# A change to a kernel

A Trainium2 kernel in Tile for eight cores. Each change is traced through the code before it is run; then its result is given, and at the end why.

## The inputs

From the reference program:

~~~python
kernel_name = 'mk_prb_d2_jaxref_r8_1bbb47'
~~~

The reference program's inputs, by name, type and shape, before any split over the cores:

~~~text
L0_attn_x: bfloat16 [2, 1024, 256]
L0_attn_Wq: bfloat16 [256, 256]
L0_attn_bq: bfloat16 [256]
L0_attn_Wk: bfloat16 [256, 64]
L0_attn_bk: bfloat16 [64]
L0_attn_Wv: bfloat16 [256, 64]
L0_attn_bv: bfloat16 [64]
L0_attn_Wo: bfloat16 [256, 256]
L0_attn_bo: bfloat16 [256]
L0_ffn_w_gating: bfloat16 [2, 256, 1024]
L0_ffn_w_linear: bfloat16 [1024, 256]
L1_attn_wq: bfloat16 [256, 256]
L1_attn_wk: bfloat16 [256, 256]
L1_attn_wv: bfloat16 [256, 256]
L1_attn_wo: bfloat16 [256, 256]
L1_attn_inv_freq: bfloat16 [8]
L1_ffn_w_gate_up: bfloat16 [2048, 256]
L1_ffn_w_proj: bfloat16 [256, 1024]
~~~

## The kernel

This version passes the check below.

~~~python
import math
import ml_dtypes
import numpy as np
import concourse.bass as bass
from concourse import mybir
BF = mybir.dt.bfloat16
F32 = mybir.dt.float32
I32 = mybir.dt.int32
I16 = mybir.dt.int16
ALU = mybir.AluOpType
ACTF = mybir.ActivationFunctionType
AX = mybir.AxisListType
ALLC = ("core_a", "core_b", "hbm")
SHIFTROW = -56.0
BIG = 1024.0
NPAIR = 9
def input_shard_spec():
    return {
        "L0_attn_x": ("core_a", None, None),
        "L0_ffn_w_gating": (None, None, ALLC),
        "L0_ffn_w_linear": (ALLC, None),
        "L1_ffn_w_gate_up": (ALLC, None),
        "L1_ffn_w_proj": (None, ALLC),
        "L1_attn_wq": (ALLC, None),
        "L1_attn_wk": (ALLC, None),
        "L1_attn_wv": (ALLC, None),
        "L1_attn_wo": (ALLC, None),
    }
def _pair_block(j, i):
    return j - i if i <= j else i - j - 1
def _tables():
    inv = 1.0 / (10000.0 ** (np.arange(0, 8, 2, dtype=np.float32) / np.float32(8)))
    pos = np.arange(1024, dtype=np.float32)
    fr = np.outer(pos, inv.astype(np.float32)).astype(np.float32)
    cos = np.repeat(np.cos(fr), 2, axis=-1).astype(np.float32)
    sin = np.repeat(np.sin(fr), 2, axis=-1).astype(np.float32)
    sin[:, 0::2] *= -1.0
    tab = np.zeros((4, 128, NPAIR, 18), np.float32)
    for j in range(4):
        for i in range(NPAIR):
            b = _pair_block(j, i)
            tab[j, :, i, 0:8] = cos[b * 128:(b + 1) * 128]
            tab[j, :, i, 8:16] = sin[b * 128:(b + 1) * 128]
            tab[j, :, i, 16] = 1.0 if i <= j else 0.0
            tab[j, :, i, 17] = 0.0 if i <= j else 1.0
    return tab
def kernel(tc, ins, outs):
    nc = tc.nc
    out = outs[0]
    tab_d = nc.inline_tensor(_tables(), name="c_tab")
    k_idx = np.arange(128)
    cst = np.zeros((128, 256), np.float32)
    cst[:, 0:128] = np.eye(128)
    cst[:, 128:256] = (k_idx[:, None] <= k_idx[None, :]).astype(np.float32)
    cst_d = nc.inline_tensor(cst.astype(ml_dtypes.bfloat16), name="c_cst")
    slot = np.arange(128) % 8
    onehot = (slot[None, :] == np.arange(8)[:, None]).astype(np.float32)
    msk = np.zeros((128, 640), np.float32)
    for j in range(4):
        msk[32 * j:32 * j + 8, 0:128] = onehot
        msk[32 * j:32 * j + 8, 128:640] = np.tile(-BIG * (1.0 - onehot), (1, 4))
    msk_d = nc.inline_tensor(msk.astype(ml_dtypes.bfloat16), name="c_msk")
    wo_scr = nc.dram_tensor("wo_scr", [256, 256], BF)
    qkv_scr = [nc.dram_tensor("qkv_scr%d" % w, [256, 256], BF) for w in range(3)]
    pid_s = nc.sync.partition_id() % 4
    pid_a = nc.scalar.partition_id() % 4
    pid_g = nc.gpsimd.partition_id() % 4
    pid_v = nc.vector.partition_id() % 4
    def ind(pj, i):
        return (pj * (-1) + (i + 7)) >> 3
    def block(pj, i):
        if i == 0:
            return pj
        if i >= 4:
            return pj * (-1) + (i - 1)
        t = ind(pj, i)
        return (pj + (-i)) + t * (pj * (-2) + (2 * i - 1))
    from contextlib import ExitStack
    with ExitStack() as es:
        sb = es.enter_context(tc.tile_pool(name="sb", bufs=1))
        wk_pool = es.enter_context(tc.tile_pool(name="wk", bufs=2))
        pP = es.enter_context(tc.tile_pool(name="pP", bufs=10))
        ps = es.enter_context(tc.tile_pool(name="ps", bufs=1, space=bass.MemoryType.PSUM))
        ET = mybir.EngineType
        es.enter_context(tc.manual_schedule(engines={ET.PE, ET.Activation, ET.DVE, ET.Pool}))
        def st_tile(shape, dt=F32, name="st"):
            return ps.tile(shape, dt, tag="st", bufs=3, name=name)
        def mm_tile(shape, dt=F32, name="mm"):
            return ps.tile(shape, dt, tag="mm", bufs=1, name=name)
        V = nc.vector
        S = nc.scalar
        G = nc.gpsimd
        PE = nc.tensor
        xs = sb.tile([128, NPAIR, 256], BF, name="xs")
        xin = ins["L0_attn_x"]
        def load_x(eng, pj, i):
            b = block(pj, i)
            if not isinstance(b, int):
                b = b.with_bounds(min_val=0, max_val=7)
            eng.dma_start(out=xs[:, i, :], in_=xin[0, bass.ds(b * 128, 128), :])
        tab = sb.tile([128, NPAIR, 18], F32, name="tab")
        cstt = sb.tile([128, 256], BF, name="cstt")
        wkv = sb.tile([128, 2, 128], BF, name="wkv")
        wq = sb.tile([128, 2, 256], BF, name="wq")
        brow = sb.tile([128, 640], BF, name="brow")
        wo = sb.tile([128, 2, 256], BF, name="wo")
        raw0 = sb.tile([128, 768], BF, name="raw0")
        raw1 = sb.tile([128, 768], BF, name="raw1")
        raw2 = sb.tile([128, 256], BF, name="raw2")
        epst = sb.tile([128, 1], F32, name="epst")
        V.memset(epst[:], 1e-5)
        dum = sb.tile([128, 4], F32, name="dum")
        S.activation(dum[:, 0:1], epst[:], ACTF.Sqrt)
        mhalf = sb.tile([128, 4], F32, name="mhalf")
        kpad = sb.tile([128, NPAIR, 8, 32], BF, name="kpad")
        S.memzero(kpad[:, 1:8].rearrange("p a b d -> p (a b d)"))
        V.memset(brow[:], 0.0)
        WQE = nc.gpsimd
        WQE.dma_start(out=cstt[:], in_=cst_d[:, :])
        WQE.dma_start(out=wkv[:, :, 0:64], in_=ins["L0_attn_Wk"].rearrange("(c p) n -> p c n", p=128))
        WQE.dma_start(out=wkv[:, :, 64:128], in_=ins["L0_attn_Wv"].rearrange("(c p) n -> p c n", p=128))
        WQE.dma_start(out=wq[:], in_=ins["L0_attn_Wq"].rearrange("(c p) n -> p c n", p=128))
        bias = lambda nm, o, n: nc.sync.dma_start(out=brow[0:1, o:o + n], in_=ins[nm][:].unsqueeze(0))
        load_x(nc.sync, pid_s, 0)
        load_x(nc.scalar, pid_a, 8)
        nc.gpsimd.dma_start(out=tab[:], in_=tab_d[bass.ds(pid_g, 1), :, :, :].rearrange("a p t c -> (a p) t c"))
        load_x(nc.scalar, pid_a, 5)
        load_x(nc.sync, pid_s, 4)
        bias("L0_attn_bk", 0, 64)
        bias("L0_attn_bv", 64, 64)
        bias("L0_attn_bq", 128, 256)
        load_x(nc.sync, pid_s, 6)
        load_x(nc.sync, pid_s, 7)
        load_x(nc.gpsimd, pid_g, 1)
        load_x(nc.gpsimd, pid_g, 2)
        load_x(nc.sync, pid_s, 3)
        r0 = raw0[:, 0:512].rearrange("p (g c n) -> p g c n", g=2, c=2)
        for g in range(2):
            G.dma_start(out=r0[:, g], in_=ins["L0_ffn_w_gating"][g].rearrange("(c p) n -> p c n", p=128))
        G.dma_start(out=raw0[:, 512:768], in_=ins["L0_ffn_w_linear"][:, :])
        nc.sync.dma_start(out=raw1[:, 0:512].rearrange("p (c n) -> p c n", c=2), in_=ins["L1_ffn_w_gate_up"].rearrange("(c p) n -> p c n", p=128))
        nc.sync.dma_start(out=raw1[:, 512:768].rearrange("p (c n) -> p c n", c=2), in_=ins["L1_ffn_w_proj"].rearrange("(c p) n -> p c n", p=128))
        for w, nm in enumerate(("L1_attn_wq", "L1_attn_wk", "L1_attn_wv", "L1_attn_wo")):
            nc.sync.dma_start(out=raw2[32 * w:32 * w + 32, :], in_=ins[nm][:, :])
        nc.sync.dma_start(out=wo[:], in_=ins["L0_attn_Wo"].rearrange("(c p) n -> p c n", p=128))
        nc.sync.dma_start(out=brow[0:1, 384:640], in_=ins["L0_attn_bo"][:].unsqueeze(0))
        mskt = sb.tile([128, 640], BF, name="mskt")
        nc.sync.dma_start(out=mskt[:], in_=msk_d[:, :])
        ident = cstt[:, 0:128]
        tri = cstt[:, 128:256]
        ones = sb.tile([128, 128], BF, name="ones")
        V.memset(ones[:], 0.0)
        V.memset(ones[0:1, :], 1.0)
        zrow = sb.tile([1, 512], BF, name="zrow")
        V.memset(zrow[:], 0.0)
        onec = sb.tile([128, 1], BF, name="onec")
        V.memset(onec[:], 1.0)
        qpad = sb.tile([128, 2, 8, 4, 32], BF, name="qpad")
        V.memset(kpad[:, 0::8], 0.0)
        G.memset(mhalf[:], -0.5)
        V.memset(qpad[:].rearrange("p a b c d -> p (a b c d)"), 0.0)
        V.memset(qpad[:, :, :, :, 8], SHIFTROW)
        V.memset(kpad[:, 0::8, :, 8], 1.0)
        V.memset(kpad[:, 1:8, :, 8], 1.0)
        mv = sb.tile([128, NPAIR, 2], F32, name="mv")
        rstd = sb.tile([128, NPAIR], F32, name="rstd")
        nmr = sb.tile([128, NPAIR], F32, name="nmr")
        xn = sb.tile([128, NPAIR, 256], BF, name="xn")
        xnT = sb.tile([128, NPAIR, 2, 128], BF, name="xnT")
        qT = sb.tile([128, 2, 2, 4, 128], BF, name="qT")
        kT = sb.tile([128, NPAIR, 2, 128], BF, name="kT")
        vab = sb.tile([128, NPAIR, 8, 18], BF, name="vab")
        qsel = sb.tile([128, 3, 2, 4, 128], BF, name="qsel")
        mA = tab[:, :, 16:17]
        mB = tab[:, :, 17:18]
        def stats(t):
            st6 = wk_pool.tile([128, 6], F32, tag="st6", bufs=4, name="st6")
            V.bn_stats(st6[:], xs[:, t, :])
            V.bn_aggr(mv[:, t, :], st6[:])
        def pool_rsqrt(dst, var, n, add):
            a = wk_pool.tile([128, n], F32, tag="nwa", name="nwa")
            G.tensor_scalar(out=a[:], in0=var, scalar1=1.0, scalar2=add, op0=ALU.mult, op1=ALU.add)
            G.tensor_tensor(out=dst, in0=a[:], in1=mhalf[:, 0:n], op=ALU.pow)
        def xnorm(eng, t, dst=None):
            eng.tensor_scalar(out=xn[:, t, :] if dst is None else dst, in0=xs[:, t, :], scalar1=mv[:, t, 0:1], scalar2=rstd[:, t:t + 1], op0=ALU.subtract, op1=ALU.mult)
        def swap_rope(src, tabs, dst, shape, tagp):
            t1 = wk_pool.tile([128] + shape, F32, tag=tagp + "1", name="t1")
            t2 = wk_pool.tile([128] + shape, F32, tag=tagp + "2", name="t2")
            V.tensor_tensor(out=t1[:], in0=src, in1=tabs(0, 8, 1), op=ALU.mult)
            ix = (slice(None),) * len(shape)
            for e in range(2):
                V.tensor_tensor(out=t2[ix + (slice(e, None, 2),)], in0=src[ix + (slice(1 - e, None, 2),)], in1=tabs(8 + e, 16, 2), op=ALU.mult)
            V.tensor_tensor(out=dst, in0=t1[:], in1=t2[:], op=ALU.add)
        def kv_mm(pk, a, t):
            for kc in range(2):
                PE.matmul(pk[:, a, 0:128], lhsT=xnT[:, t, kc, :], rhs=wkv[:, kc, :], start=(kc == 0), stop=False)
            PE.matmul(pk[:, a, 0:128], lhsT=ones[:], rhs=brow[:, 0:128], start=False, stop=True)
        def sl(t0, T, step):
            return slice(t0, t0 + (T - 1) * step + 1, step)
        def k_side(pk, t0, T, step):
            ts = sl(t0, T, step)
            kv = pk[:, 0:T, 0:64].rearrange("p t (h d) -> p t h d", d=8)
            swap_rope(kv, lambda a, b, st: tab[:, ts, a:b:st].unsqueeze(2).to_broadcast([128, T, 8, (b - a + st - 1) // st]), kpad[:, ts, :, 0:8], [T, 8, 8], "rk%d" % T)
        def v_side(pk, t0, T, step, halves):
            ts = sl(t0, T, step)
            vv = pk[:, 0:T, 64:128].rearrange("p t (h d) -> p t h d", d=8)
            if "A" in halves:
                V.tensor_tensor(out=vab[:, ts, :, 0:8], in0=vv, in1=mA[:, ts].unsqueeze(2).to_broadcast([128, T, 8, 8]), op=ALU.mult)
            if "B" in halves:
                V.tensor_tensor(out=vab[:, ts, :, 9:17], in0=vv, in1=mB[:, ts].unsqueeze(2).to_broadcast([128, T, 8, 8]), op=ALU.mult)
        def k_tr(ptk, a, t):
            for s in range(2):
                PE.transpose(ptk[:, a, s, :], kpad[:, t, 4 * s:4 * s + 4, :].rearrange("p j d -> p (j d)"), ident)
        def e4m3(src, dst, n, minexp, tagp, bufs=2):
            e = wk_pool.tile([128, n], BF, tag=tagp + "e", bufs=bufs, name="e")
            V.tensor_scalar(out=e[:].bitcast(I16), in0=src.bitcast(I16), scalar1=0x7F80, scalar2=None, op0=ALU.bitwise_and)
            V.tensor_scalar(out=e[:], in0=e[:], scalar1=float(2.0 ** minexp), scalar2=1.5 * 2.0 ** 4, op0=ALU.max, op1=ALU.mult)
            t = wk_pool.tile([128, n], BF, tag=tagp + "t", bufs=bufs, name="t")
            V.tensor_tensor(out=t[:], in0=src, in1=e[:], op=ALU.add)
            V.tensor_tensor(out=dst, in0=t[:], in1=e[:], op=ALU.subtract)
        pay0 = sb.tile([128, 768], BF, name="pay0")
        pay1 = sb.tile([128, 1024], BF, name="pay1")
        gat0 = sb.tile([128, 8, 768], BF, name="gat0")
        gat1 = sb.tile([128, 8, 1024], BF, name="gat1")
        def weights0_a():
            e = sb.tile([128, 768], BF, name="w8e")
            V.tensor_scalar(out=e[:].bitcast(I16), in0=raw0[:].bitcast(I16), scalar1=0x7F80, scalar2=None, op0=ALU.bitwise_and)
            V.tensor_scalar(out=e[:], in0=e[:], scalar1=float(2.0 ** -6), scalar2=1.5 * 2.0 ** 4, op0=ALU.max, op1=ALU.mult)
            w0[0] = e
        def weights0_b():
            e = w0[0]
            t = sb.tile([128, 768], BF, name="w8t")
            G.tensor_tensor(out=t[:], in0=raw0[:], in1=e[:], op=ALU.add)
            G.tensor_tensor(out=pay0[:], in0=t[:], in1=e[:], op=ALU.subtract)
            G.tensor_scalar(out=pay0[:, 512:768], in0=pay0[:, 512:768], scalar1=0.5, scalar2=1.0, op0=ALU.mult, op1=ALU.mult)
        own = (0, 8)
        for t in own:
            stats(t)
            S.activation(rstd[:, t:t + 1], mv[:, t, 1:2], ACTF.Sqrt, bias=epst[:])
        pt2 = mm_tile([128, 2, 2, 128], BF, name="pt2")
        for a, t in enumerate(own):
            V.reciprocal(rstd[:, t:t + 1], rstd[:, t:t + 1])
            xnorm(V, t)
            for c in range(2):
                PE.transpose(pt2[:, a, c, :], xn[:, t, c * 128:(c + 1) * 128], ident)
        V.tensor_copy(out=xnT[:, 0], in_=pt2[:, 0])
        S.copy(out=xnT[:, 8], in_=pt2[:, 1])
        S.activation(dum[:, 1:2], epst[:], ACTF.Exp)
        stats(4)
        stats(5)
        wqp = wq[:].rearrange("p c (s j g d) -> p c s g j d", s=2, j=4, g=4)
        bqp = brow[:, 128:384].rearrange("p (s j g d) -> p s g j d", s=2, j=4, g=4)
        pa = st_tile([128, 2, 512], F32, name="pa")
        def q_mm(c):
            for s in range(2):
                o = pa[:, c, 128 * s:128 * s + 128].rearrange("p (g j d) -> p g j d", g=4, j=4)
                for kc in range(2):
                    PE.matmul(o, lhsT=xnT[:, own[c], kc, :], rhs=wqp[:, kc, s], start=(kc == 0), stop=False)
                PE.matmul(o, lhsT=ones[:], rhs=bqp[:, s], start=False, stop=True)
        def kv_own(c):
            for kc in range(2):
                PE.matmul(pa[:, c, 256:384], lhsT=xnT[:, own[c], kc, :], rhs=wkv[:, kc, :], start=(kc == 0), stop=False)
            PE.matmul(pa[:, c, 256:384], lhsT=ones[:], rhs=brow[:, 0:128], start=False, stop=True)
        def q_rope(c, s0, n):
            swap_rope(pa[:, c, 128 * s0:128 * s0 + 128 * n].rearrange("p (x d) -> p x d", d=8), lambda a, b, st: tab[:, own[c], a:b:st].unsqueeze(1).to_broadcast([128, 16 * n, (b - a + st - 1) // st]),
                      qpad[:, c, 4 * s0:4 * s0 + 4 * n, :, 0:8].rearrange("p x j d -> p (x j) d"), [16 * n, 8], "rq%d" % n)
        def k_own(c):
            kv = pa[:, c, 256:320].rearrange("p (h d) -> p h d", d=8)
            swap_rope(kv, lambda x, y, st: tab[:, own[c], x:y:st].unsqueeze(1).to_broadcast([128, 8, (y - x + st - 1) // st]), kpad[:, own[c], :, 0:8], [8, 8], "rko")
        def v_own(c):
            V.tensor_tensor(out=vab[:, own[c], :, 9 * c:9 * c + 8], in0=pa[:, c, 320:384].rearrange("p (h d) -> p h d", d=8), in1=(mB if c else mA)[:, own[c]].unsqueeze(1).to_broadcast([128, 8, 8]), op=ALU.mult)
        def q_tr(ptq, c, s0, n):
            for x in range(4 * s0, 4 * s0 + 4 * n):
                PE.transpose(ptq[:, x, :], qpad[:, c, x].rearrange("p j d -> p (j d)"), ident)
        kv_own(0)
        q_mm(0)
        kv_own(1)
        q_mm(1)
        k_own(0)
        ptk0 = ps.tile([128, 2, 2, 128], BF, tag="acc", name="ptk0")
        k_tr(ptk0, 0, 0)
        q_rope(0, 0, 1)
        ptq0 = mm_tile([128, 8, 128], BF, name="ptq0")
        q_tr(ptq0, 0, 0, 1)
        S.copy(out=kT[:, 0], in_=ptk0[:, 0])
        S.copy(out=qT[:, 0, 0], in_=ptq0[:, 0:4])
        q_rope(0, 1, 1)
        stats(6)
        stats(7)
        pool_rsqrt(rstd[:, 4:8], mv[:, 4:8, 1], 4, 1e-5)
        G.tensor_copy(out=vab[:, :, :, 8], in_=mA.to_broadcast([128, NPAIR, 8]))
        G.tensor_copy(out=vab[:, :, :, 17], in_=mB.to_broadcast([128, NPAIR, 8]))
        w0 = {}
        def own8a():
            q_tr(ptq0, 0, 1, 1)
            V.tensor_copy(out=qT[:, 0, 1], in_=ptq0[:, 4:8])
            k_own(1)
            q_rope(1, 0, 2)
        def own8b():
            k_tr(ptk0, 1, 8)
            ptq1 = mm_tile([128, 8, 128], BF, name="ptq1")
            q_tr(ptq1, 1, 0, 2)
            weights0_a()
            V.tensor_copy(out=kT[:, 8], in_=ptk0[:, 1])
            V.tensor_copy(out=qT[:, 1].rearrange("p s g n -> p (s g) n"), in_=ptq1[:])
            for t in (4, 5):
                xnorm(V, t)
        def xn67():
            for t in (6, 7):
                xnorm(V, t)
            v_own(0)
            v_own(1)
        def q_select():
            for i in (1, 2, 3):
                ci = ind(pid_v, i).with_bounds(min_val=0, max_val=1)
                V.tensor_copy(out=qsel[:, i - 1].rearrange("p s g n -> p (s g n)"), in_=qT[:, bass.ds(ci, 1)].rearrange("p c s g n -> p (c s g n)"))
        oN = sb.tile([128, 2, 256], BF, name="oN")
        oT = sb.tile([128, 2, 256], BF, name="oT")
        last_pair = 3
        accs = {}
        def s_exp(m, s, i):
            sps = [st_tile([128, 2, 512], name="sp") for _ in range(2)]
            for j in range(4):
                if i == 0:
                    q_op = qT[32 * j:32 * j + 9, 0, s]
                elif i >= 4:
                    q_op = qT[32 * j:32 * j + 9, 1, s]
                else:
                    q_op = qsel[32 * j:32 * j + 9, i - 1, s]
                PE.matmul(sps[j // 2][:, j % 2, :], lhsT=kT[32 * j:32 * j + 9, i, s, :], rhs=q_op.rearrange("p g n -> p (g n)"), start=True, stop=True)
            Ps = []
            for jj in range(2):
                P = pP.tile([128, 2, 4, 128], BF, tag="P", name="P")
                S.activation(P[:].rearrange("p a g n -> p (a g n)"), sps[jj][:].rearrange("p a n -> p (a n)"), ACTF.Exp, scale=1.0 / math.sqrt(8.0))
                Ps.append(P)
            return Ps
        def mask(P, eng):
            eng.tensor_tensor(out=P[:].rearrange("p a g n -> p (a g) n"), in0=P[:].rearrange("p a g n -> p (a g) n"), in1=tri.unsqueeze(1).to_broadcast([128, 8, 128]), op=ALU.mult)
        def acc_init(s):
            accs[s] = ps.tile([128, 16, 18], F32, tag="acc", name="acc%d" % s)
            PE.matmul(accs[s][:].rearrange("p a b -> p (a b)"), lhsT=zrow[:, 0:128], rhs=zrow[:, 0:288], start=True, stop=False, skip_group_check=True)
        def pv(s, i, jj, P):
            lo, hi = (0, 9) if i == 0 else ((9, 18) if i >= 4 else (0, 18))
            for a in range(2):
                j = jj * 2 + a
                for g in range(4):
                    PE.matmul(accs[s][:, j * 4 + g, lo:hi], lhsT=P[:, a, g, :], rhs=vab[:, i, s * 4 + j, lo:hi], start=False, stop=(i == last_pair), skip_group_check=True)
        def attn_out(s):
            av = accs[s][:].rearrange("p h (c e) -> p h c e", c=2)
            rec = wk_pool.tile([128, 16, 2], F32, tag="rec", name="rec")
            V.reciprocal(rec[:], av[:, :, :, 8])
            for c in range(2):
                V.tensor_tensor(out=oN[:, c, 128 * s:128 * s + 128].rearrange("p (h d) -> p h d", d=8), in0=av[:, :, c, 0:8], in1=rec[:, :, c:c + 1].to_broadcast([128, 16, 8]), op=ALU.mult)
        def attn_tr(s, tile_fn):
            pto = tile_fn([128, 2, 128], BF, name="pto")
            for c in range(2):
                PE.transpose(pto[:, c, :], oN[:, c, 128 * s:128 * s + 128], ident)
            V.tensor_copy(out=oT[:, s, :], in_=pto[:].rearrange("p c n -> p (c n)"))
        ob = {}
        def others_tr(t0, T):
            p = mm_tile([128, T, 2, 128], BF, name="pt2b")
            for a in range(T):
                for c in range(2):
                    PE.transpose(p[:, a, c, :], xn[:, t0 + a, c * 128:(c + 1) * 128], ident)
            V.tensor_copy(out=xnT[:, t0:t0 + T], in_=p[:])
        def others_mm(t0, T):
            pk = mm_tile([128, 4, 128], F32, name="pk")
            for a in range(T):
                kv_mm(pk, a, t0 + a)
            k_side(pk, t0, T, 1)
            v_side(pk, t0, T, 1, "AB" if t0 < 4 else "B")
        def others_kt(t0, T):
            ptk = mm_tile([128, T, 2, 128], BF, name="ptk")
            for a in range(T):
                k_tr(ptk, a, t0 + a)
            V.tensor_copy(out=kT[:, t0:t0 + T], in_=ptk[:])
        def others_late():
            for t in (1, 2, 3):
                stats(t)
            pool_rsqrt(rstd[:, 1:4], mv[:, 1:4, 1], 3, 1e-5)
        def others_xn():
            for t in (1, 2, 3):
                xnorm(V, t)
        hold = []
        def weights1():
            w3 = raw1[:].rearrange("p (g n) -> p g n", n=64)
            sc = sb.tile([128, 12], F32, name="sc")
            V.tensor_reduce(out=sc[:], in_=w3, axis=AX.X, op=ALU.add, apply_absolute_value=True)
            scb = sb.tile([128, 12], BF, name="scb")
            V.tensor_scalar(out=scb[:], in0=sc[:], scalar1=1.0 / 64.0, scalar2=1e-8, op0=ALU.mult, op1=ALU.max)
            hold.append(scb)
            rsc = sb.tile([128, 12], F32, name="rsc")
            V.reciprocal(rsc[:], scb[:])
            wn = sb.tile([128, 12, 64], F32, name="wn")
            G.tensor_tensor(out=wn[:], in0=w3, in1=rsc[:].unsqueeze(2).to_broadcast([128, 12, 64]), op=ALU.mult)
            hold.append(wn)
        def weights1_b():
            wn, scb = hold[1], hold[0]
            wa = sb.tile([128, 12, 64], BF, name="wa")
            wb = sb.tile([128, 12, 64], BF, name="wb")
            V.tensor_scalar(out=wa[:], in0=wn[:], scalar1=0.501953125, scalar2=None, op0=ALU.is_gt)
            V.tensor_scalar(out=wb[:], in0=wn[:], scalar1=-0.501953125, scalar2=None, op0=ALU.is_lt)
            G.tensor_tensor(out=wa[:], in0=wa[:], in1=wb[:], op=ALU.subtract)
            what = sb.tile([128, 12, 64], BF, name="what")
            G.tensor_tensor(out=what[:], in0=wa[:], in1=scb[:].unsqueeze(2).to_broadcast([128, 12, 64]), op=ALU.mult)
            hold.append(what)
        def weights1_t():
            whf = hold[2][:].rearrange("p g n -> p (g n)")
            pt = mm_tile([128, 8, 128], BF, name="pt")
            for hb in range(2):
                for kc in range(2):
                    PE.transpose(pt[:, hb * 2 + kc, :], whf[:, hb * 256 + kc * 128:hb * 256 + kc * 128 + 128], ident)
            for dc in range(2):
                PE.transpose(pt[:, 4 + dc, :], whf[:, 512 + dc * 128:512 + dc * 128 + 128], ident)
            for kc in range(2):
                PE.transpose(pt[:, 6 + kc, :], raw2[:, kc * 128:kc * 128 + 128], ident)
            V.tensor_copy(out=pay1[:], in_=pt[:].rearrange("p a b -> p (a b)"))
        def gather0():
            with tc.collective(replica_groups=[list(range(8))], shared_outs=[gat0[:]], sems=1) as cc:
                (ra,) = cc.sems
                ia = cc.remote_dma_broadcast_einops(gat0[:], pay0[:], remote_sem=ra, repeat="R p f -> S p R f")
                cc.wait_inc(ra, ia, acquire=[gat0[:]])
        def gather1():
            with tc.collective(replica_groups=[list(range(8))], shared_outs=[gat1[:]], sems=1) as cc:
                (rb,) = cc.sems
                ib = cc.remote_dma_broadcast_einops(gat1[:], pay1[:], remote_sem=rb, repeat="R p f -> S p R f")
                cc.wait_inc(rb, ib, acquire=[gat1[:]])
        wg = gat0[:, :, 0:512].rearrange("p r (g c n) -> p r g c n", g=2, c=2)
        wlin = gat0[:, :, 512:768]
        wgu = gat1[:, :, 0:512].rearrange("p r (h c n) -> p r h c n", h=2, c=2)
        wpr = gat1[:, :, 512:768]
        wat = gat1[:, :, 768:1024].rearrange("p r (c w n) -> p r c w n", c=2, w=4)
        wat2 = sb.tile([128, 2, 4, 256], BF, name="wat2")
        woT = sb.tile([128, 16, 256], BF, name="woT")
        def l1_weights():
            for kc in range(2):
                G.tensor_copy(out=wat2[:, kc].rearrange("p w (r n) -> p w r n", r=8), in_=wat[:, :, kc].rearrange("p r w n -> p w r n"))
            nc.sync.dma_start(out=wo_scr[:, :].rearrange("(c p) n -> p c n", p=128), in_=wat2[:, :, 3, :])
            for j in range(4):
                nc.sync.dma_start(out=woT[32 * j:32 * j + 16], in_=wo_scr[:, :].rearrange("(h d) o -> d h o", d=16))
        xq = sb.tile([128, 2, 256], BF, name="xq")
        xqT = sb.tile([128, 2, 256], BF, name="xqT")
        actq = sb.tile([128, 8, 256], BF, name="actq")
        ffi = []
        def ffn0_in():
            xf = wk_pool.tile([128, 2, 256], F32, tag="xf", bufs=1, name="xf")
            for c, t in enumerate(own):
                xnorm(G, t, xf[:, c])
            ffi.append(xf)
        def ffn0_in_b():
            xf = ffi[0]
            e = wk_pool.tile([128, 2, 256], F32, tag="xe", bufs=1, name="xe")
            V.tensor_scalar(out=e[:].bitcast(I32), in0=xf[:].bitcast(I32), scalar1=0x7F800000, scalar2=None, op0=ALU.bitwise_and)
            V.tensor_scalar(out=e[:], in0=e[:], scalar1=2.0 ** -6, scalar2=1.5 * 2.0 ** 20, op0=ALU.max, op1=ALU.mult)
            G.tensor_tensor(out=xf[:], in0=xf[:], in1=e[:], op=ALU.add)
            G.tensor_tensor(out=xq[:], in0=xf[:], in1=e[:], op=ALU.subtract)
        def ffn0_in_t():
            ptx = mm_tile([128, 2, 2, 128], BF, name="ptx")
            for c in range(2):
                for kc in range(2):
                    PE.transpose(ptx[:, kc, c, :], xq[:, c, kc * 128:(kc + 1) * 128], ident)
            V.tensor_copy(out=xqT[:], in_=ptx[:].rearrange("p k c n -> p k (c n)"))
        gu0 = {}
        def ffn0_mm(h2, gu):
            pg = mm_tile([128, 2, 256], F32, name="pg")
            for a in range(2):
                hb = h2 * 2 + a
                for kc in range(2):
                    PE.matmul(pg[:, a, :], lhsT=wg[:, hb, gu, kc, :], rhs=xqT[:, kc, :], start=(kc == 0), stop=(kc == 1))
            dst = wk_pool.tile([128, 2, 256], BF, tag="gu%d" % gu, name="gu")
            gu0[(h2, gu)] = dst
            V.tensor_copy(out=dst[:], in_=pg[:])
        def ffn0_tanh(h2):
            gb = gu0[(h2, 0)]
            w1 = wk_pool.tile([128, 2, 256], BF, tag="w1", name="w1")
            G.tensor_tensor(out=w1[:], in0=gb[:], in1=gb[:], op=ALU.mult)
            G.tensor_scalar(out=w1[:], in0=w1[:], scalar1=0.044715, scalar2=1.0, op0=ALU.mult, op1=ALU.add)
            G.tensor_tensor(out=w1[:], in0=w1[:], in1=gb[:], op=ALU.mult)
            gu0[(h2, 3)] = w1
        def ffn0_tanh2(h2):
            th = wk_pool.tile([128, 2, 256], F32, tag="th", name="th")
            S.activation(th[:], gu0[(h2, 3)][:], ACTF.Tanh, scale=math.sqrt(2.0 / math.pi))
            gu0[(h2, 2)] = th
        def ffn0_act(h2):
            gb, ub, th = (gu0[(h2, x)] for x in range(3))
            g2 = wk_pool.tile([128, 2, 256], BF, tag="g2", name="g2")
            V.scalar_tensor_tensor(out=g2[:], in0=th[:], scalar=1.0, in1=gb[:], op0=ALU.add, op1=ALU.mult)
            V.tensor_tensor(out=g2[:], in0=g2[:], in1=ub[:], op=ALU.mult)
            e4m3(g2[:].rearrange("p a n -> p (a n)"), actq[:, 2 * h2:2 * h2 + 2, :].rearrange("p a n -> p (a n)"), 512, -5.0, "a8")
        xw = {}
        def px_w(h2):
            if h2 == 0:
                xw[0] = mm_tile([128, 2, 256], F32, name="px")
            px = xw[0]
            for c in range(2):
                for hb in (2 * h2, 2 * h2 + 1):
                    PE.matmul(px[:, c, :], lhsT=actq[:, hb, c * 128:(c + 1) * 128], rhs=wlin[:, hb, :], start=(hb == 0 and c == 0), stop=False, skip_group_check=True)
        def px_o(s):
            px = xw[0]
            for c in range(2):
                PE.matmul(px[:, c, :], lhsT=oT[:, s, c * 128:(c + 1) * 128], rhs=wo[:, s, :], start=False, stop=(s == 1), skip_group_check=True)
                if s == 0:
                    PE.matmul(px[:, c, :], lhsT=ones[:], rhs=brow[:, 384:640], start=False, stop=False, skip_group_check=True)
        dg = {}
        dgpv = lambda m, jj: pv(seq[m][0], seq[m][1], jj, dg[m][jj])
        hooks = {
            0: [own8a],
            1: [own8b, weights0_b, gather0, lambda: others_tr(4, 2)],
            2: [xn67, lambda: others_mm(4, 2), lambda: others_kt(4, 2), lambda: others_tr(6, 2), lambda: acc_init(0), lambda: mask(dg[0][0], G)],
            3: [lambda: others_mm(6, 2), lambda: others_kt(6, 2), lambda: mask(dg[0][1], V), others_late, lambda: mask(dg[2][0], G)],
            4: [lambda: mask(dg[2][1], V), others_xn, lambda: mask(dg[1][0], G)],
            5: [lambda: dgpv(0, 0), lambda: dgpv(0, 1), lambda: others_tr(1, 3), lambda: mask(dg[1][1], G), q_select],
            6: [lambda: others_mm(1, 3), lambda: dgpv(2, 0), lambda: dgpv(2, 1), ffn0_in],
            7: [lambda: others_kt(1, 3), ffn0_in_b],
            8: [ffn0_in_t, lambda: ffn0_mm(0, 0), lambda: mask(dg[3][0], V), lambda: ffn0_tanh(0)],
            9: [lambda: ffn0_mm(0, 1), lambda: ffn0_tanh2(0), lambda: mask(dg[3][1], V), weights1],
            10: [lambda: ffn0_mm(1, 0), lambda: ffn0_tanh(1), lambda: ffn0_act(0)],
            11: [lambda: attn_out(0), lambda: ffn0_mm(1, 1), lambda: ffn0_tanh2(1), weights1_b],
            12: [lambda: acc_init(1), lambda: ffn0_mm(2, 0), lambda: ffn0_tanh(2), lambda: ffn0_act(1)],
            13: [lambda: dgpv(1, 0), lambda: dgpv(1, 1), lambda: ffn0_mm(2, 1), lambda: ffn0_tanh2(2)],
            14: [lambda: dgpv(3, 0), lambda: dgpv(3, 1), lambda: ffn0_mm(3, 0), lambda: ffn0_tanh(3), lambda: ffn0_act(2)],
            15: [lambda: ffn0_mm(3, 1), lambda: ffn0_tanh2(3), weights1_t, gather1],
            16: [lambda: attn_tr(0, mm_tile), lambda: ffn0_act(3), lambda: px_w(0), lambda: px_w(1)],
            17: [lambda: px_w(2), lambda: px_o(0), l1_weights],
        }
        pre = {}
        seq = [(0, 0), (1, 0), (0, 8), (1, 8)]
        seq += [(s, i) for s in range(2) for i in (4, 5, 6, 7, 1, 2, 3)]
        pend = []
        for m, (s, i) in enumerate(seq):
            for fn in pre.get(m, ()):
                fn()
            Ps = s_exp(m, s, i)
            if m < 4:
                dg[m] = Ps
            else:
                pend += [(s, i, jj, Ps[jj]) for jj in range(2)]
            while len(pend) > (2 if m != 11 else 2):
                if pend[0][0] == 1 and 1 not in accs:
                    break
                pv(*pend.pop(0))
            for fn in hooks.get(m, ()):
                fn()
        for p in pend:
            pv(*p)
        attn_out(1)
        px_w(3)
        attn_tr(1, st_tile)
        px_o(1)
        px = xw[0]
        x1 = sb.tile([128, 2, 256], F32, name="x1")
        mv1 = sb.tile([128, 2, 2], F32, name="mv1")
        for c in range(2):
            V.tensor_tensor(out=x1[:, c, :], in0=px[:, c, :], in1=xs[:, 8 * c, :], op=ALU.add)
        sts = [wk_pool.tile([128, 6], F32, tag="st6", bufs=4, name="st6b") for _ in range(2)]
        for c in range(2):
            V.bn_stats(sts[c][:], x1[:, c, :])
        for c in range(2):
            V.bn_aggr(mv1[:, c, :], sts[c][:])
        rs1 = sb.tile([128, 2], F32, name="rs1")
        pool_rsqrt(rs1[:], mv1[:, :, 1], 2, 1e-5)
        xb = sb.tile([128, 2, 256], BF, name="xb")
        pt3 = mm_tile([128, 2, 2, 128], BF, name="pt3")
        for c in range(2):
            V.tensor_scalar(out=xb[:, c, :], in0=x1[:, c, :], scalar1=mv1[:, c, 0:1], scalar2=rs1[:, c:c + 1], op0=ALU.subtract, op1=ALU.mult)
            for kc in range(2):
                PE.transpose(pt3[:, kc, c, :], xb[:, c, kc * 128:(kc + 1) * 128], ident)
        xbT = sb.tile([128, 2, 256], BF, name="xbT")
        V.tensor_copy(out=xbT[:, 0], in_=pt3[:, 0].rearrange("p c n -> p (c n)"))
        S.copy(out=xbT[:, 1], in_=pt3[:, 1].rearrange("p c n -> p (c n)"))
        q2 = sb.tile([128, 3, 16, 64], BF, name="q2")
        qkvT = sb.tile([128, 3, 2, 256], BF, name="qkvT")
        qeng = {1: nc.sync, 0: nc.sync, 2: nc.gpsimd}
        for w in (1, 0, 2):
            pw = st_tile([128, 2, 256], F32, name="pw")
            for b in range(2):
                for kc in range(2):
                    PE.matmul(pw[:, b, :], lhsT=wat2[:, kc, w, 128 * b:128 * b + 128], rhs=xbT[:, kc, :], start=(kc == 0), stop=(kc == 1))
            if w == 1:
                S.copy(out=qkvT[:, w], in_=pw[:])
            else:
                V.tensor_copy(out=qkvT[:, w], in_=pw[:])
            qeng[w].dma_start(out=qkv_scr[w].rearrange("(b p) t -> p b t", p=128), in_=qkvT[:, w])
        for w in (1, 0, 2):
            for j in range(4):
                (nc.gpsimd if w == 2 or j == 3 else nc.sync).dma_start(out=q2[32 * j:32 * j + 16, w], in_=qkv_scr[w][:, 64 * j:64 * j + 64].rearrange("(h d) t -> d h t", d=16))
        hT = sb.tile([128, 8, 256], BF, name="hT")
        h2T = sb.tile([128, 8, 256], BF, name="h2T")
        for u in range(4):
            pg = st_tile([128, 2, 2, 256], F32, name="pg1")
            for x in range(2):
                b = 2 * u + x
                for gu in range(2):
                    for kc in range(2):
                        PE.matmul(pg[:, gu, x, :], lhsT=wgu[:, gu * 4 + b // 2, b % 2, kc, :], rhs=xbT[:, kc, :], start=(kc == 0), stop=(kc == 1))
            th = wk_pool.tile([128, 2, 256], F32, tag="th", name="th1")
            S.activation(th[:], pg[:, 0], ACTF.Tanh, scale=0.5)
            gg = wk_pool.tile([128, 2, 256], F32, tag="xf", bufs=1, name="gg1")
            V.scalar_tensor_tensor(out=gg[:], in0=th[:], scalar=1.0, in1=pg[:, 0], op0=ALU.add, op1=ALU.mult)
            V.tensor_tensor(out=hT[:, 2 * u:2 * u + 2, :], in0=gg[:], in1=pg[:, 1], op=ALU.mult)
        for u in range(4):
            S.activation(h2T[:, 2 * u:2 * u + 2, :], hT[:, 2 * u:2 * u + 2, :], ACTF.Square)
        vg = sb.tile([128, 32, 17], BF, name="vg")
        V.memset(vg[:, :, 16:17], 1.0)
        def lane(w, j, a, rows):
            return q2[32 * j:32 * j + rows, w].rearrange("p h t -> p (h t)")[:, a::8]
        def s1(ah):
            tiles = [st_tile([128, 2, 4, 128], name="sp1") for _ in range(2)]
            for j in range(4):
                PE.matmul(tiles[j // 2][:, j % 2].rearrange("p a n -> p (a n)"), lhsT=mskt[32 * j:32 * j + 8, 0:128], rhs=mskt[32 * j:32 * j + 8, 128:640], start=True, stop=False, skip_group_check=True)
            for a4 in range(4):
                for j in range(4):
                    PE.matmul(tiles[j // 2][:, j % 2, a4, :], lhsT=lane(1, j, ah * 4 + a4, 16), rhs=lane(0, j, ah * 4 + a4, 16), start=False, stop=True, skip_group_check=True)
            res = []
            for jp in range(2):
                P = pP.tile([128, 8, 128], BF, tag="P", name="P1")
                S.activation(P[:], tiles[jp][:].rearrange("p a b n -> p (a b) n"), ACTF.Exp, scale=0.25)
                res.append(P)
            return res
        prr = ps.tile([128, 2], F32, tag="acc", name="prr")
        pf = mm_tile([128, 2, 256], F32, name="pf")
        for c in range(2):
            for b in range(8):
                PE.matmul(prr[:, c:c + 1], lhsT=h2T[:, b, c * 128:(c + 1) * 128], rhs=onec[:], start=(b == 0), stop=(b == 7))
        for c in range(2):
            for b in range(8):
                PE.matmul(pf[:, c, :], lhsT=hT[:, b, c * 128:(c + 1) * 128], rhs=wpr[:, b, :], start=(b == 0), stop=(b == 7))
        rr = sb.tile([128, 2], F32, name="rr")
        rv = sb.tile([128, 2], F32, name="rv")
        eps = float(np.finfo(np.float32).eps)
        V.tensor_scalar(out=rv[:], in0=prr[:], scalar1=1.0 / 1024.0, scalar2=4.0 * eps, op0=ALU.mult, op1=ALU.add)
        G.tensor_tensor(out=rr[:], in0=rv[:], in1=mhalf[:, 0:2], op=ALU.pow)
        xf1 = sb.tile([128, 2, 256], F32, name="xf1")
        for c in range(2):
            V.scalar_tensor_tensor(out=xf1[:, c, :], in0=pf[:, c, :], scalar=rr[:, c:c + 1], in1=x1[:, c, :], op0=ALU.mult, op1=ALU.add)
        P1 = {0: s1(0)}
        pvst = st_tile([128, 2, 512], F32, name="pv01")
        pvs = [pvst[:, 0, 0:128], pvst[:, 1, 0:128], mm_tile([128, 128], F32, name="pv2")[:], ps.tile([128, 128], F32, tag="acc", name="pv3")[:]]
        for g in range(32):
            j, a = g % 4, g // 4
            PE.matmul(pvs[j][:, 16 * a:16 * a + 16], lhsT=lane(2, j, a, 16), rhs=ident[32 * j:32 * j + 16, 32 * j:32 * j + 16], start=True, stop=True)
        for j in range(4):
            V.tensor_copy(out=vg[:, 8 * j:8 * j + 8, 0:16], in_=pvs[j].rearrange("p (a d) -> p a d", d=16))
        P1[1] = s1(1)
        po = st_tile([128, 2, 512], F32, name="po")
        po2 = ps.tile([128, 8, 128], BF, tag="acc", name="po2")
        V.memset(po2[:].rearrange("p a b -> p (a b)").bitcast(F32), 0.0)
        o2T = sb.tile([128, 16, 8, 8], BF, name="o2T")
        for ah in range(2):
            for jp in range(2):
                pp = po[:, ah, 136 * jp:136 * jp + 136].rearrange("p (x e) -> p x e", e=17)
                for x in range(8):
                    j, a = jp * 2 + x // 4, ah * 4 + x % 4
                    PE.matmul(pp[:, x, :], lhsT=P1[ah][jp][:, x, :], rhs=vg[:, j * 8 + a, :], start=True, stop=True)
            pp = po[:, ah, 0:272].rearrange("p (x e) -> p x e", e=17)
            r2 = wk_pool.tile([128, 16, 1], F32, tag="r2", name="r2")
            V.reciprocal(r2[:], pp[:, :, 16:17])
            ob = wk_pool.tile([128, 16, 16], BF, tag="ob", name="ob")
            V.tensor_tensor(out=ob[:], in0=pp[:, :, 0:16], in1=r2[:].to_broadcast([128, 16, 16]), op=ALU.mult)
            for x in range(16):
                j, a = x // 4, ah * 4 + x % 4
                PE.transpose(po2[32 * j:32 * j + 16, a, :], ob[:, x, :], ident)
            V.tensor_copy(out=o2T[:, :, :, 4 * ah:4 * ah + 4].rearrange("p h i a -> p a h i"), in_=po2[:, 4 * ah:4 * ah + 4].rearrange("p a (h i) -> p a h i", i=8)) if ah == 0 else S.copy(out=o2T[:, :, :, 4 * ah:4 * ah + 4].rearrange("p h i a -> p a h i"), in_=po2[:, 4 * ah:4 * ah + 4].rearrange("p a (h i) -> p a h i", i=8))
        pws = st_tile([128, 2, 512], name="pw2")
        for h in range(16):
            for j in range(4):
                PE.matmul(pws[64 * (j % 2):64 * (j % 2) + 64, j // 2, 0:256], lhsT=o2T[32 * j:32 * j + 16, h].rearrange("p i a -> p (i a)"), rhs=woT[32 * j:32 * j + 16, h, :], start=(h == 0), stop=(h == 15))
        yo = sb.tile([128, 2, 256], BF, name="yo")
        V.tensor_tensor(out=yo[:], in0=pws[:, :, 0:256], in1=xf1[:], op=ALU.add)
        every = sb.tile([128, 8, 512], BF, name="every")
        with tc.collective(replica_groups=[list(range(8))], shared_outs=[every[:]], sems=1) as cc:
            (rc,) = cc.sems
            inc = cc.remote_dma_broadcast_einops(every[:], yo[:].rearrange("p c n -> p (c n)"), remote_sem=rc, repeat="R p f -> S p R f")
            cc.wait_inc(rc, inc, acquire=[every[:]])
        ev = every[:].rearrange("p r (c n) -> p r c n", c=2)
        engs = (nc.sync, nc.scalar, nc.gpsimd)
        for b in range(2):
            engs[b].dma_start(out=out[b, 0:512, :].rearrange("(j p) n -> p j n", p=128), in_=ev[:, 4 * b:4 * b + 4, 0, :])
        for b in range(2):
            for j in range(4):
                engs[(b + 2 * j) % 3].dma_start(out=out[b, (7 - j) * 128:(8 - j) * 128, :], in_=ev[:, 4 * b + j, 1, :])
~~~

## The check

Each version is built for the chip and then run in the instruction-level simulator with its race detector on. The run must end, and the outputs must be finite and agree with the reference within bounds. A version can fail by a data race, a semaphore race, a deadlock, NaN or inf, wrong values, a read of memory that it has not written, or a refusal by the build. The simulator fills memory that was never written with NaN and refuses most reads of bytes that still belong to an earlier tile. Tile gives a tile its slot at its first write; tiles of one tag take their slots in the order in which the code first writes them, while other ready work may be reordered; a deadlock over slots is found when the kernel is built.

## Change 1, to the kernel above

~~~diff
--- before.py
+++ after.py
@@ -113,8 +113,8 @@
         S.activation(dum[:, 0:1], epst[:], ACTF.Sqrt)
         mhalf = sb.tile([128, 4], F32, name="mhalf")
         kpad = sb.tile([128, NPAIR, 8, 32], BF, name="kpad")
+        S.memzero(brow[:])
         S.memzero(kpad[:, 1:8].rearrange("p a b d -> p (a b d)"))
-        V.memset(brow[:], 0.0)
         WQE = nc.gpsimd
         WQE.dma_start(out=cstt[:], in_=cst_d[:, :])
         WQE.dma_start(out=wkv[:, :, 0:64], in_=ins["L0_attn_Wk"].rearrange("(c p) n -> p c n", p=128))
@@ -131,13 +131,13 @@
         bias("L0_attn_bq", 128, 256)
         load_x(nc.sync, pid_s, 6)
         load_x(nc.sync, pid_s, 7)
-        load_x(nc.gpsimd, pid_g, 1)
-        load_x(nc.gpsimd, pid_g, 2)
         load_x(nc.sync, pid_s, 3)
         r0 = raw0[:, 0:512].rearrange("p (g c n) -> p g c n", g=2, c=2)
         for g in range(2):
             G.dma_start(out=r0[:, g], in_=ins["L0_ffn_w_gating"][g].rearrange("(c p) n -> p c n", p=128))
         G.dma_start(out=raw0[:, 512:768], in_=ins["L0_ffn_w_linear"][:, :])
+        load_x(nc.gpsimd, pid_g, 1)
+        load_x(nc.gpsimd, pid_g, 2)
         nc.sync.dma_start(out=raw1[:, 0:512].rearrange("p (c n) -> p c n", c=2), in_=ins["L1_ffn_w_gate_up"].rearrange("(c p) n -> p c n", p=128))
         nc.sync.dma_start(out=raw1[:, 512:768].rearrange("p (c n) -> p c n", c=2), in_=ins["L1_ffn_w_proj"].rearrange("(c p) n -> p c n", p=128))
         for w, nm in enumerate(("L1_attn_wq", "L1_attn_wk", "L1_attn_wv", "L1_attn_wo")):
@@ -151,7 +151,7 @@
         ones = sb.tile([128, 128], BF, name="ones")
         V.memset(ones[:], 0.0)
         V.memset(ones[0:1, :], 1.0)
-        zrow = sb.tile([1, 512], BF, name="zrow")
+        zrow = sb.tile([1, 128], BF, name="zrow")
         V.memset(zrow[:], 0.0)
         onec = sb.tile([128, 1], BF, name="onec")
         V.memset(onec[:], 1.0)
@@ -250,32 +250,34 @@
         stats(5)
         wqp = wq[:].rearrange("p c (s j g d) -> p c s g j d", s=2, j=4, g=4)
         bqp = brow[:, 128:384].rearrange("p (s j g d) -> p s g j d", s=2, j=4, g=4)
-        pa = st_tile([128, 2, 512], F32, name="pa")
+        pa = [st_tile([128, 2, 512], F32, name="pa%d" % c) for c in range(2)]
         def q_mm(c):
             for s in range(2):
-                o = pa[:, c, 128 * s:128 * s + 128].rearrange("p (g j d) -> p g j d", g=4, j=4)
+                o = pa[c][:, 1, 128 * s:128 * s + 128].rearrange("p (g j d) -> p g j d", g=4, j=4)
                 for kc in range(2):
                     PE.matmul(o, lhsT=xnT[:, own[c], kc, :], rhs=wqp[:, kc, s], start=(kc == 0), stop=False)
                 PE.matmul(o, lhsT=ones[:], rhs=bqp[:, s], start=False, stop=True)
         def kv_own(c):
             for kc in range(2):
-                PE.matmul(pa[:, c, 256:384], lhsT=xnT[:, own[c], kc, :], rhs=wkv[:, kc, :], start=(kc == 0), stop=False)
-            PE.matmul(pa[:, c, 256:384], lhsT=ones[:], rhs=brow[:, 0:128], start=False, stop=True)
+                PE.matmul(pa[c][:, 0, 0:128], lhsT=xnT[:, own[c], kc, :], rhs=wkv[:, kc, :], start=(kc == 0), stop=False)
+            PE.matmul(pa[c][:, 0, 0:128], lhsT=ones[:], rhs=brow[:, 0:128], start=False, stop=True)
         def q_rope(c, s0, n):
-            swap_rope(pa[:, c, 128 * s0:128 * s0 + 128 * n].rearrange("p (x d) -> p x d", d=8), lambda a, b, st: tab[:, own[c], a:b:st].unsqueeze(1).to_broadcast([128, 16 * n, (b - a + st - 1) // st]),
+            swap_rope(pa[c][:, 1, 128 * s0:128 * s0 + 128 * n].rearrange("p (x d) -> p x d", d=8), lambda a, b, st: tab[:, own[c], a:b:st].unsqueeze(1).to_broadcast([128, 16 * n, (b - a + st - 1) // st]),
                       qpad[:, c, 4 * s0:4 * s0 + 4 * n, :, 0:8].rearrange("p x j d -> p (x j) d"), [16 * n, 8], "rq%d" % n)
         def k_own(c):
-            kv = pa[:, c, 256:320].rearrange("p (h d) -> p h d", d=8)
+            kv = pa[c][:, 0, 0:64].rearrange("p (h d) -> p h d", d=8)
             swap_rope(kv, lambda x, y, st: tab[:, own[c], x:y:st].unsqueeze(1).to_broadcast([128, 8, (y - x + st - 1) // st]), kpad[:, own[c], :, 0:8], [8, 8], "rko")
         def v_own(c):
-            V.tensor_tensor(out=vab[:, own[c], :, 9 * c:9 * c + 8], in0=pa[:, c, 320:384].rearrange("p (h d) -> p h d", d=8), in1=(mB if c else mA)[:, own[c]].unsqueeze(1).to_broadcast([128, 8, 8]), op=ALU.mult)
+            V.tensor_tensor(out=vab[:, own[c], :, 9 * c:9 * c + 8], in0=pa[c][:, 0, 64:128].rearrange("p (h d) -> p h d", d=8), in1=(mB if c else mA)[:, own[c]].unsqueeze(1).to_broadcast([128, 8, 8]), op=ALU.mult)
         def q_tr(ptq, c, s0, n):
             for x in range(4 * s0, 4 * s0 + 4 * n):
                 PE.transpose(ptq[:, x, :], qpad[:, c, x].rearrange("p j d -> p (j d)"), ident)
+        w0 = {}
         kv_own(0)
         q_mm(0)
         kv_own(1)
         q_mm(1)
+        weights0_a()
         k_own(0)
         ptk0 = ps.tile([128, 2, 2, 128], BF, tag="acc", name="ptk0")
         k_tr(ptk0, 0, 0)
@@ -285,22 +287,22 @@
         S.copy(out=kT[:, 0], in_=ptk0[:, 0])
         S.copy(out=qT[:, 0, 0], in_=ptq0[:, 0:4])
         q_rope(0, 1, 1)
+        v_own(0)
         stats(6)
         stats(7)
         pool_rsqrt(rstd[:, 4:8], mv[:, 4:8, 1], 4, 1e-5)
         G.tensor_copy(out=vab[:, :, :, 8], in_=mA.to_broadcast([128, NPAIR, 8]))
         G.tensor_copy(out=vab[:, :, :, 17], in_=mB.to_broadcast([128, NPAIR, 8]))
-        w0 = {}
         def own8a():
             q_tr(ptq0, 0, 1, 1)
             V.tensor_copy(out=qT[:, 0, 1], in_=ptq0[:, 4:8])
             k_own(1)
             q_rope(1, 0, 2)
+            v_own(1)
         def own8b():
             k_tr(ptk0, 1, 8)
             ptq1 = mm_tile([128, 8, 128], BF, name="ptq1")
             q_tr(ptq1, 1, 0, 2)
-            weights0_a()
             V.tensor_copy(out=kT[:, 8], in_=ptk0[:, 1])
             V.tensor_copy(out=qT[:, 1].rearrange("p s g n -> p (s g) n"), in_=ptq1[:])
             for t in (4, 5):
@@ -308,8 +310,6 @@
         def xn67():
             for t in (6, 7):
                 xnorm(V, t)
-            v_own(0)
-            v_own(1)
         def q_select():
             for i in (1, 2, 3):
                 ci = ind(pid_v, i).with_bounds(min_val=0, max_val=1)
@@ -338,7 +338,7 @@
             eng.tensor_tensor(out=P[:].rearrange("p a g n -> p (a g) n"), in0=P[:].rearrange("p a g n -> p (a g) n"), in1=tri.unsqueeze(1).to_broadcast([128, 8, 128]), op=ALU.mult)
         def acc_init(s):
             accs[s] = ps.tile([128, 16, 18], F32, tag="acc", name="acc%d" % s)
-            PE.matmul(accs[s][:].rearrange("p a b -> p (a b)"), lhsT=zrow[:, 0:128], rhs=zrow[:, 0:288], start=True, stop=False, skip_group_check=True)
+            PE.matmul(accs[s][:].rearrange("p a b -> p (a b)"), lhsT=zrow[:], rhs=brow[0:1, 0:288], start=True, stop=False, skip_group_check=True)
         def pv(s, i, jj, P):
             lo, hi = (0, 9) if i == 0 else ((9, 18) if i >= 4 else (0, 18))
             for a in range(2):
@@ -357,23 +357,33 @@
                 PE.transpose(pto[:, c, :], oN[:, c, 128 * s:128 * s + 128], ident)
             V.tensor_copy(out=oT[:, s, :], in_=pto[:].rearrange("p c n -> p (c n)"))
         ob = {}
+        def o_tile(t0, shape, dt, name):
+            if t0 == 6:
+                return ps.tile(shape, dt, tag="acc", name=name)
+            return mm_tile(shape, dt, name=name)
         def others_tr(t0, T):
-            p = mm_tile([128, T, 2, 128], BF, name="pt2b")
+            p = o_tile(t0, [128, T, 2, 128], BF, "pt2b")
             for a in range(T):
                 for c in range(2):
                     PE.transpose(p[:, a, c, :], xn[:, t0 + a, c * 128:(c + 1) * 128], ident)
-            V.tensor_copy(out=xnT[:, t0:t0 + T], in_=p[:])
+            ob[t0] = p
+        def others_ev(t0, T):
+            V.tensor_copy(out=xnT[:, t0:t0 + T], in_=ob[t0][:])
         def others_mm(t0, T):
-            pk = mm_tile([128, 4, 128], F32, name="pk")
+            pk = o_tile(t0, [128, T, 128], F32, "pk")
+            ob[t0] = pk
             for a in range(T):
                 kv_mm(pk, a, t0 + a)
-            k_side(pk, t0, T, 1)
-            v_side(pk, t0, T, 1, "AB" if t0 < 4 else "B")
+        def others_rope(t0, T):
+            k_side(ob[t0], t0, T, 1)
+            v_side(ob[t0], t0, T, 1, "AB" if t0 < 4 else "B")
         def others_kt(t0, T):
-            ptk = mm_tile([128, T, 2, 128], BF, name="ptk")
+            ptk = o_tile(t0, [128, T, 2, 128], BF, "ptk")
             for a in range(T):
                 k_tr(ptk, a, t0 + a)
-            V.tensor_copy(out=kT[:, t0:t0 + T], in_=ptk[:])
+            ob[t0] = ptk
+        def others_ke(t0, T):
+            V.tensor_copy(out=kT[:, t0:t0 + T], in_=ob[t0][:])
         def others_late():
             for t in (1, 2, 3):
                 stats(t)
@@ -504,22 +514,22 @@
         dg = {}
         dgpv = lambda m, jj: pv(seq[m][0], seq[m][1], jj, dg[m][jj])
         hooks = {
-            0: [own8a],
-            1: [own8b, weights0_b, gather0, lambda: others_tr(4, 2)],
-            2: [xn67, lambda: others_mm(4, 2), lambda: others_kt(4, 2), lambda: others_tr(6, 2), lambda: acc_init(0), lambda: mask(dg[0][0], G)],
-            3: [lambda: others_mm(6, 2), lambda: others_kt(6, 2), lambda: mask(dg[0][1], V), others_late, lambda: mask(dg[2][0], G)],
-            4: [lambda: mask(dg[2][1], V), others_xn, lambda: mask(dg[1][0], G)],
-            5: [lambda: dgpv(0, 0), lambda: dgpv(0, 1), lambda: others_tr(1, 3), lambda: mask(dg[1][1], G), q_select],
-            6: [lambda: others_mm(1, 3), lambda: dgpv(2, 0), lambda: dgpv(2, 1), ffn0_in],
-            7: [lambda: others_kt(1, 3), ffn0_in_b],
-            8: [ffn0_in_t, lambda: ffn0_mm(0, 0), lambda: mask(dg[3][0], V), lambda: ffn0_tanh(0)],
-            9: [lambda: ffn0_mm(0, 1), lambda: ffn0_tanh2(0), lambda: mask(dg[3][1], V), weights1],
+            0: [own8a, weights0_b, gather0, ffn0_in],
+            1: [own8b, lambda: others_tr(4, 2)],
+            2: [lambda: others_ev(4, 2), xn67, lambda: others_mm(4, 2), lambda: others_tr(6, 2), lambda: others_rope(4, 2), lambda: others_ev(6, 2), lambda: mask(dg[0][0], G)],
+            3: [lambda: others_kt(4, 2), lambda: others_mm(6, 2), lambda: others_ke(4, 2), lambda: others_rope(6, 2), lambda: mask(dg[2][0], G)],
+            4: [lambda: others_kt(6, 2), lambda: mask(dg[0][1], V), lambda: others_ke(6, 2), others_late, lambda: mask(dg[2][1], V), lambda: acc_init(0), lambda: mask(dg[1][0], G)],
+            5: [lambda: dgpv(0, 0), lambda: dgpv(0, 1), others_xn, ffn0_in_b, lambda: mask(dg[1][1], G)],
+            6: [lambda: others_tr(1, 3), lambda: others_ev(1, 3), lambda: dgpv(2, 0), lambda: dgpv(2, 1), q_select, lambda: mask(dg[3][0], G)],
+            7: [lambda: others_mm(1, 3), lambda: others_rope(1, 3), weights1, lambda: mask(dg[3][1], G)],
+            8: [lambda: others_kt(1, 3), lambda: others_ke(1, 3), ffn0_in_t, lambda: ffn0_mm(0, 0)],
+            9: [lambda: ffn0_tanh(0), lambda: ffn0_mm(0, 1), weights1_b, lambda: ffn0_tanh2(0)],
             10: [lambda: ffn0_mm(1, 0), lambda: ffn0_tanh(1), lambda: ffn0_act(0)],
-            11: [lambda: attn_out(0), lambda: ffn0_mm(1, 1), lambda: ffn0_tanh2(1), weights1_b],
+            11: [lambda: attn_out(0), lambda: ffn0_mm(1, 1), lambda: ffn0_tanh2(1)],
             12: [lambda: acc_init(1), lambda: ffn0_mm(2, 0), lambda: ffn0_tanh(2), lambda: ffn0_act(1)],
             13: [lambda: dgpv(1, 0), lambda: dgpv(1, 1), lambda: ffn0_mm(2, 1), lambda: ffn0_tanh2(2)],
             14: [lambda: dgpv(3, 0), lambda: dgpv(3, 1), lambda: ffn0_mm(3, 0), lambda: ffn0_tanh(3), lambda: ffn0_act(2)],
-            15: [lambda: ffn0_mm(3, 1), lambda: ffn0_tanh2(3), weights1_t, gather1],
+            15: [lambda: ffn0_mm(3, 1), weights1_t, gather1, lambda: ffn0_tanh2(3)],
             16: [lambda: attn_tr(0, mm_tile), lambda: ffn0_act(3), lambda: px_w(0), lambda: px_w(1)],
             17: [lambda: px_w(2), lambda: px_o(0), l1_weights],
         }
~~~

### Trace

1. The diff, in order.
 - `brow` is zeroed by `S.memzero(brow[:])` instead of `V.memset`.
 - `load_x` for slots 1 and 2 moves behind the `raw0` loads on the Pool queue.
 - `zrow` shrinks from [1, 512] to [1, 128].
 - `pa` becomes two `st` tiles: kv in index 0 (columns 0:128), q in index 1 (columns 0:256).
 - `w0 = {}` and `weights0_a()` move ahead of `k_own(0)`. `v_own(0)` moves ahead of the loop, and `v_own(1)` into `own8a`.
 - `acc_init` takes `brow[0:1, 0:288]` as rhs.
 - `others_tr/mm/kt` are split from their evacuations `others_ev/rope/ke`, with handles in `ob`. The t0 = 6 group uses tag `acc`.
 - The `hooks` table is rewritten for steps 0 to 9 and 15.

2. `brow`. The memzero stands before the `bias(...)` DMAs and before the `L0_attn_bo` DMA in the code, so the tracked write-after-write keeps zero first and biases second. ScalarE may write SBUF, and the same call form on `kpad` builds. This closes.

3. `acc_init` operands. `lhsT=zrow[:]` is [1, 128] and the rhs is [1, 288], both on partition 0, output 16·18 = 288 columns in one bank. Is a nonzero rhs harmful? Columns 0:288 hold bk, bv and part of bq, all finite, and every product has a zero factor from `V.memset(zrow[:], 0.0)`. The accumulator starts at 0.

4. Moved loads. `xs` slots 1 and 2 are read first by `others_late` in hook 4, long after; `raw0` is read by `weights0_a` on DVE. The Pool queue issues those DMAs with no dependence on a DVE result that follows `weights0_a`, so no cycle shows. `w0` is bound before `weights0_a()` runs, and `weights0_b` in hook 0 reads `w0[0]`.

5. `st` slots. Each tile is 2·512·4 = 4096 bytes, two banks; three slots give six banks, plus `mm` and `acc` make eight.
 - `pa0` takes slot 0 and `pa1` slot 1.
 - At m = 0 the two `sp` tiles take slot 2 and then slot 0. Slot 0 needs `pa0`'s readers done: `k_own(0)`, `q_rope(0,0,1)`, `q_rope(0,1,1)`, `v_own(0)`. All stand before the loop.
 - At m = 1 the tiles take slots 1 and 2. `pa1`'s readers are `k_own(1)`, `q_rope(1,0,2)` and `v_own(1)`, all in `own8a` in hook 0, ahead of `s_exp(1)`.

 So the moved `v_own` calls are what free the slots in time. No deadlock.

6. `first_mm` inside `pa[c]`. kv is in the first bank, the two q groups in the second, run one after another to completion. Each group's start clears bits only; the finished group's data stays, as the Trainium skill's PSUM page says of the zero region. Nothing breaks.

7. Tag `acc` with one slot. Order of first writes: `ptk0`, `pt2b` for t0 = 6 (hook 2), `pk` (hook 3), `ptk` (hook 4), `acc0` (hook 4).
 - `ptk0`'s last read is `V.tensor_copy(out=kT[:, 8], ...)` in hook 1.
 - `pt2b` is read by `others_ev(6, 2)` in hook 2, after `others_tr(6, 2)`.
 - `pk` is read by `others_rope(6, 2)` in hook 3, `ptk` by `others_ke(6, 2)` in hook 4, and `acc_init(0)` follows that.

 Each release precedes the next first write.

8. When is `accs[0]` first needed? At m = 4 `pend` has 2 entries, so nothing pops. At m = 5 it has 4 and two pop, calling `pv(0, 4, ...)`; `acc_init(0)` ran in hook 4. Good. `dgpv(0, ·)` in hook 5 follows both masks of `dg[0]` (hooks 2 and 4).

9. Handles in `ob`. For t0 = 4: tr (hook 1), ev (2), mm (2), rope (2), kt (3), ke (3). Each consumer follows the producer that set `ob[4]` and precedes the next one. The t0 = 6 chain runs likewise. For t0 = 1: tr and ev in hook 6, mm and rope in hook 7, kt and ke in hook 8. Tag `mm` is handed on in that same order. `pk` is now [128, T, 128]; with T = 3 it is 1536 bytes, within a bank, and `k_side` slices 0:T.

10. Now `kT` against its readers. `seq` has four entries, then `(4, 5, 6, 7, 1, 2, 3)` per s. So m = 4, 5, 6, 7 use i = 4, 5, 6, 7; m = 8, 9, 10 use i = 1, 2, 3.
 - m = 0, 1 use kT[:, 0], copied before the loop. m = 2, 3 use kT[:, 8], from hook 1.
 - m = 4, 5 use slots written by `others_ke(4, 2)` in hook 3.
 - m = 6, 7 use slots written by `others_ke(6, 2)` in hook 4.
 - m = 8 uses slot 1. Who writes it? Only `V.tensor_copy(out=kT[:, t0:t0 + T], in_=ob[t0][:])` with t0 = 1, that is `others_ke(1, 3)`, in hook 8.

11. Which runs first at m = 8? The loop body is `for fn in pre.get(m, ())`, then `Ps = s_exp(m, s, i)`, then the pops, then `for fn in hooks.get(m, ())`. `pre = {}`, so nothing runs early. `s_exp(8, 0, 1)` issues `PE.matmul(..., lhsT=kT[32 * j:32 * j + 9, i, s, :], ...)` with i = 1, s = 0 before `others_kt(1, 3)` and `others_ke(1, 3)` are traced. Before the change `others_kt(1, 3)`, with its copy, sat in hook 7.

12. Can dependency tracking or scheduling repair that? Dependencies follow program order, so the later DVE copy becomes a write after the PE read. PE and DVE are under `tc.manual_schedule`, and the PE transposes of `others_kt` stand behind this matmul. No other write covers `kT[:, 1]`: no memset of `kT` exists, and `sb` has one buffer. So the bytes read are never-written ones.

13. What follows from it: 4 matmuls read 9 rows of unwritten `kT`, NaN in the simulator. The scores and both P tiles become NaN, and `pv(0, 1, ...)` at m = 9 adds them into `acc0`, then `oN`, `oT`, px and the output. The qsel operand is sound: `q_select` is in hook 6. Slots 2 and 3, read at m = 9 and 10, are written by hook 8 in time.

14. Remaining moves. `ffn0_in` in hook 0 reads `xs`, `mv` and `rstd` of tiles 0 and 8, all ready. `ffn0_in_b` in hook 5, `ffn0_in_t` in hook 8 and `ffn0_mm` behind it keep their order. `weights1` (7), `weights1_b` (9) and `weights1_t` (15) fill `hold` in order. Masks of `dg[3]` in hooks 6 and 7 precede `dgpv(3, ·)` in hook 14.

15. Weighing. One fault was found, and it is certain on every schedule: step 8 reads `kT[:, 1]` before any write. It is an unwritten read first, and NaN only as its consequence; no race is involved because the later write is ordered behind the read. The forecast is a failure by a read of never-written memory, with NaN as the nearest alternative description.

Verdict before the run: it reads memory that it has not written, or goes out of bounds (chance of passing: 3 in 100).

### Result

The version read memory that it had not written, or went out of bounds.

~~~text
concourse.bass_interp.WorkerFailure: Worker process crashed during simulation: 1 (exit code 1), 2 (exit code 1), 3 (exit code 1), 4 (exit code 1), 5 (exit code 1), 6 (exit code 1), 7 (exit code 1)
Worker 1 raised RuntimeError: Attempt to read data for sbuf tensor kT_184 (id: 30) accessed memory that's uninitialized
(The other workers' errors are in this exception's `raised`, and on stderr.)
~~~

## Trying a fix

Steps 10 to 13 already found this: the message's `kT_184`, raised by worker 1, is the `kT` slot 1 that `s_exp(8, 0, 1)` reads. A repair must trace `others_kt(1, 3)` and `others_ke(1, 3)` before step 8; the end of hook 7's key chain is the earliest place.

~~~diff
--- before.py
+++ after.py
@@ -522,6 +522,6 @@
             5: [lambda: dgpv(0, 0), lambda: dgpv(0, 1), others_xn, ffn0_in_b, lambda: mask(dg[1][1], G)],
             6: [lambda: others_tr(1, 3), lambda: others_ev(1, 3), lambda: dgpv(2, 0), lambda: dgpv(2, 1), q_select, lambda: mask(dg[3][0], G)],
-            7: [lambda: others_mm(1, 3), lambda: others_rope(1, 3), weights1, lambda: mask(dg[3][1], G)],
-            8: [lambda: others_kt(1, 3), lambda: others_ke(1, 3), ffn0_in_t, lambda: ffn0_mm(0, 0)],
+            7: [lambda: others_mm(1, 3), lambda: others_rope(1, 3), lambda: others_kt(1, 3), lambda: others_ke(1, 3), weights1, lambda: mask(dg[3][1], G)],
+            8: [ffn0_in_t, lambda: ffn0_mm(0, 0)],
             9: [lambda: ffn0_tanh(0), lambda: ffn0_mm(0, 1), weights1_b, lambda: ffn0_tanh2(0)],
             10: [lambda: ffn0_mm(1, 0), lambda: ffn0_tanh(1), lambda: ffn0_act(0)],
~~~

`kT` slots 1 to 3 are now written in hook 7, before `s_exp(8, 0, 1)`. The `mm` tag keeps its order: `pk`, `ptk`, then `ptx`, each freed by a DVE read already queued, so no slot cycle appears. No tile is added. The remaining risk is a second fault hidden behind the first, in the moved early weights, the `acc` hand-over or the 10 P buffers; recounting their first writes and last reads shows none. Chance of passing: 92 in 100.

The patched version passed the check.

The pass confirms that tracing `others_kt(1, 3)` and `others_ke(1, 3)` before step 8 cures the unwritten read; the patched version was not run on a chip. It gives up the one-hook gap between `others_rope(1, 3)` and the key transposes. "the earliest place" is false: with `others_mm` and `others_rope` moved too, the chain could follow `others_ev(1, 3)` in hook 6. By the code, the empty `pre`, keyed at 8, would also serve.

## Why change 1 failed

The deciding rule is Tile's: dependencies follow program order, so a copy traced after the matmul waits for it and cannot feed it. Before the change, `others_kt(1, 3)` included its evacuation and stood one hook ahead of the first read, which protected it. By the code, a chip would be harmed too, because the matmul would multiply leftover SBUF bytes into the scores (not run).

The trace in hindsight. The forecast was right, by the right cause. Steps 10 and 11 decided it.

Step 1 is false in one count: "rewritten for steps 0 to 9 and 15". Hook 11 changes as well, losing `weights1_b`, which step 14 does place in hook 9. The verdict does not depend on it. Step 14 is also loose in saying that `weights1_t` fills `hold`: `weights1` and `weights1_b` append to it, and `weights1_t` only reads `hold[2]`. The order that the step asserts is right.

Step 5's slot numbers assume a fixed rotation, which the first kernel speaks against. There `pa` is still read by `v_own` in hook 2, so a rotation would have made `s_exp(1, 1, 0)` wait for it, behind DVE copies that need later PE transposes, and yet that kernel is built and passes. The step's finding that no deadlock arises holds; that `v_own(1)` had to move for it is not shown.

Step 13's chain of NaN scores into `acc0` and the output was not run; the simulator stopped at the read. Its counts hold.

The patched version keeps the changes closed in steps 2 to 8, so its pass bears out those closings under this checker.

To carry over. When a software-pipelined schedule splits a stage and spreads its pieces over later hook slots, take each loop step's main call, find the index it reads, and confirm that the final evacuation of that index is traced before that call: ahead of the loop, in an earlier step's hook, or in a hook that runs before the call in the same step. A hook that runs after the call in the same step is too late.
